# A change to a kernel

A Trainium2 kernel in raw Bass. Each change is traced through the code before it is run; then its result is given, and at the end why.

## The inputs

From the reference program:

~~~python
kernel_name = 'mk_vit_tower_cls_d1_tok_img512_r4_04ffef'
~~~

The reference program's inputs, by name, type and shape:

~~~text
x: float32 [64, 2, 104, 104]
cls_tok: float32 [1, 1, 128]
L0_tok_gamma: float32 [10, 104, 104]
L0_tok_beta: float32 [10, 104, 104]
L0_tok_W: float32 [128, 10, 8, 8]
L0_tok_b: float32 [128]
L0_attn_x_mark_enc: float32 [32, 128, 4]
L0_attn_x_dec: float32 [32, 64, 128]
L0_attn_x_mark_dec: float32 [32, 64, 4]
L0_attn_edge_index: int32 [2, 1024]
L0_attn_W1: float32 [1, 4]
L0_attn_b1: float32 [4]
L0_attn_W2: float32 [4, 4]
L0_attn_b2: float32 [4]
L0_attn_Wp: float32 [128, 640]
L0_attn_bp: float32 [128]
L0_ffn_ln_g: float32 [128]
L0_ffn_ln_b: float32 [128]
L0_ffn_Wq: float32 [128, 128]
L0_ffn_Wk: float32 [128, 128]
L0_ffn_Wv: float32 [128, 128]
L0_ffn_Wo: float32 [128, 128]
L0_ffn_qn_g: float32 [64]
L0_ffn_kn_g: float32 [64]
L0_ffn_gate_W: float32 [128, 8]
L0_ffn_gate_b: float32 [8]
L0_ffn_W1: float32 [8, 128, 512]
L0_ffn_b1: float32 [8, 512]
L0_ffn_W2: float32 [8, 512, 128]
L0_ffn_b2: float32 [8, 128]
~~~

## The kernel

This version passes the check below. Parts that the changes do not touch are left out, as marked.

~~~python
from contextlib import ExitStack
import concourse.bass as bass
from concourse import mybir
F32 = mybir.dt.float32
F16 = mybir.dt.float16
I32 = mybir.dt.int32
ALU = mybir.AluOpType
ACT = mybir.ActivationFunctionType
AX = mybir.AxisListType
B, C, S = 64, 2, 104
HP, PATCH = 4, 8
NP = S // PATCH
FRAME = S + 2 * HP
NG1 = FRAME // PATCH
SHIFTS = 5
D = 128
TOK = NP * NP + 1
NB = 4
G = B // NB
T = NB * TOK
TH = T // 2
QC = TOK // 2
TILES = T // QC
H, DH = 2, 64
E, FF = 8, 512
CH = FF // D
SLOTS = E * CH
GATE_PARTS = ((0, 1), (1, 4), (4, E))
LAG = 3
NHID, NPART = 3, 4
EPS_TOK, EPS_LN, EPS_L2 = 1e-7, 1e-5, 1e-12
EDGES = 1024
EK = EDGES // 128
STAGE = E * FF // 2
AREA = 23800
LN2_SLOTS = {"cast": 0, "hx": 1, "hx_lo": 2}
GATE_SLOTS = {"turn": 1, "turned": 0}
QK_SLOTS = {"q": 5, "k": 7, "sums": 9, "root0": 9, "root1": 9, "root2": 10, "wide": 12, "cast": 14, "kn": 13}
EARLY_SLOTS = {"fix0": 4, "fix1": 5, "fix2": 7, "fix3": 8, "tok_hi": 10, "mean": 16, "dev": 15, "sq": 17,
               "var": 19, "root0": 19, "root1": 19, "root2": 20, "cast": 23, "xn": 22, "xn_lo": 23, "edges": 27,
               "relu0": 27, "relu1": 28, "relu2": 29, "relu3": 30}
RSQRT_SEED = 0x5F3759DF
W_ROW = 8
MASKED = -1e30
COUNT = C * SHIFTS * S * S
KP = C * PATCH * PATCH
R1, R0 = 4, 4
COL_B1, COL_TB, COL_BP, COL_LNG, COL_LNB, COL_CLS, COL_QN, COL_KN = 0, 32, 33, 34, 35, 36, 37, 38
PACK_A = {"gamma": SHIFTS * NP * NP, "conv_w": SHIFTS * D}
PACK_B = {"beta": SHIFTS * NP * NP, "cols": 39, "scal": 28, "wp": 5 * D, "wv_t": D, "wo": D,
          "wqk": 2 * D, "gate_w": E, "gate_b": E, "b2": E}
def vit_tower(nc, cells1, cells0, pack_a, pack_b, edge, w1, w2, out):
    with ExitStack() as ctx:
        def sb(name, shape, dt=F32):
            return ctx.enter_context(nc.sbuf_tensor(name, shape, dt))
        def sem(name):
            return ctx.enter_context(nc.semaphore(name))
        bank = [ctx.enter_context(nc.psum_tensor(f"pair{i}", [128, 2, 512], F32)) for i in range(4)]
        hid_ps = bank[0:2]
        eo_ps = bank[2]
        fr_ps = bank[3]
        def flat(pair):
            return pair[:, :, :].rearrange("p b n -> p (b n)")
        def halves(ps):
            return ps[:, :, 0:TH]
        def two(ap):
            return ap.rearrange("p (b n) -> p b n", b=2)
# ... lines 68 to 90 left out
        head_m = sb("head_m", [128, 128])
# ... lines 92 to 103 left out
        eps = sb("eps", [128, 4])
        edge_i = sb("edge_i", [128, 2 * EK], I32)
        edge_f = sb("edge_f", [128, 2 * EK])
        deg = sb("deg", [128, 4])
        stat = sb("stat", [128, 8 * B])
        img = sb("img", [128, 2 * B])
        root_in, root, root_t = (sb(n, [QC, 6 * TILES]) for n in ("root_in", "root", "root_t"))
        ROOTS = {"qk": slice(0, 4 * TILES), "ln1": slice(4 * TILES, 5 * TILES), "ln2": slice(5 * TILES, 6 * TILES)}
        rq = root[:, 0:2 * TILES]
        mx = sb("mx", [QC, NB * 4])
        nbias = sb("nbias", [QC, NB * 4])
        sm = sb("sm", [QC, NB * 4])
        rs = sb("rs", [QC, NB * 4])
        lg = sb("lg", [QC, TILES * E])
        lge = sb("lge", [QC, TILES * E])
        gts = sb("gts", [QC, TILES * E])
        gm = sb("gm", [QC, TILES * 2])
        gt_t = sb("gt_t", [E, T])
        gate_dram = nc.dram_tensor("gate_scratch", (E, T), F32, kind="Internal").ap()
        at = [0]
        def take(n, whole=area):
            at[0] += n
            return whole[:, at[0] - n:at[0]]
        N1, N0 = NG1 * B, NP * B
        row1 = [take(N1) for _ in range(R1)]
        row0 = [take(N0) for _ in range(R0)]
        sq1 = [take(N1) for _ in range(2)]
        sum_x, sum_sq, rim_x, rim_sq = (take(N1) for _ in range(4))
        xg = [[take(N0) for _ in range(SHIFTS)] for _ in range(2)]
        assert at[0] <= AREA
        at[0] = 0
        oh = take(2 * EK * D // 2, stage_all).bitcast(F16)
        iota_f, adj_n, adj = (take(D, stage_all) for _ in range(3))
        assert at[0] <= STAGE
        at[0] = 0
        dev, sq, h1 = take(T), take(T), take(4 * T)
        sqk, fix = h1[:, 0:T], h1[:, T:T + NB * NP * NP]
        xh, qs, kb, sqq = (take(T) for _ in range(4))
# ... lines 142 to 176 left out
        q_ps, q_ready, k_ps, k_ready = map(sem, ("q_ps", "q_ready", "k_ps", "k_ready"))
        ss_ready, ss_ps, wide_ready, kn_ready = map(sem, ("ss_ready", "ss_ps", "wide_ready", "kn_ready"))
# ... lines 179 to 182 left out
        logit_ps, lg_step, lge_ready, gate_step = map(sem, ("logit_ps", "lg_step", "lge_ready", "gate_step"))
# ... lines 184 to 188 left out
        PREP_PE, PREP_ACT, PREP_DVE = 8, 9, 22
        def col(n):
            return cols[:, n:n + 1]
        def tokens(g):
            return two(ht[:, bass.ds(g * T, T)])
        SCORE = H * 3 * QC
        def score_at(h, c):
            return h * 3 * QC + c * QC, (c + 1) * QC
        def score_ps_at(b):
            return hid_ps[b // 2][0:QC, :, (b % 2) * 3 * QC:(b % 2 + 1) * 3 * QC]
        def hi_on_act(slot):
            return slot % CH > 0
        def his(g, slot):
            return g * (SLOTS - E) + len([n for n in range(slot) if hi_on_act(n)])
        def steps_in(slots, slot):
            return [step for step, n in slots.items() if n == slot]
        def conv_ps(p):
            return (fr_ps, eo_ps)[p % 2]
        block = ctx.enter_context(nc.Block())
        @block.sync
        def _(sp):
            def load1(a):
                if a >= R1:
                    sp.wait_ge(mul_done, SHIFTS * (a - R1 + 1))
                    sp.wait_ge(xsum_done, a - R1 + 2)
                    sp.wait_ge(xsq_done, a - R1 + 2)
                sp.dma_start(row1[a % R1], cells1[a]).then_inc(row1_in[a % R1], 16)
            def load0(p):
                if p >= R0:
                    sp.wait_ge(mul_done, SHIFTS * (p - R0 + 1))
                sp.dma_start(row0[p % R0], cells0[p]).then_inc(row0_in[p % R0], 16)
# ... lines 220 to 232 left out
            sp.dma_start(staged[1], w1[:, STAGE:2 * STAGE]).then_inc(w_in[1], 16)
            def gates(g, later=True):
                sp.wait_ge(gt_ready, g + 1)
                sp.dma_start(gate_dram, gt_t[:, :]).then_inc(gate_out, 16)
                sp.wait_ge(gate_out, 16 * (g + 1))
                if later:
                    sp.wait_ge(tmp_ready, g * E)
                for n, (e0, e1) in enumerate(GATE_PARTS):
                    sp.dma_start(gbc[:, e0 * T:e1 * T], gate_dram[e0:e1, :].rearrange("e t -> (e t)")
                                 .partition_broadcast(128)).then_inc(gate_in[n], 16)
            def store(g):
                sp.wait_ge(acc_step, E * (g + 1))
                sp.dma_start(out[:, bass.ds(g * T, T)], acc).then_inc(out_done, 16)
# ... lines 246 to 256 left out
        def _(pool):
            pool.memset(ident[:, :], 0.0).then_inc(pool_prep, 1)
            pool.memset(mask[:, :], 0.0).then_inc(pool_prep, 1)
            pool.memset(head_m[:, :], 0.0).then_inc(pool_prep, 1)
            pool.iota(iota_f, [[1, D]], base=0, channel_multiplier=0,
                      allow_small_or_imprecise_dtypes=True).then_inc(pool_prep, 1)
            pool.memset(mean_m[:, :], 1.0 / D).then_inc(pool_prep, 1)
            pool.memset(count_m[:, :], 1.0 / COUNT).then_inc(pool_prep, 1)
            for n, v in enumerate((EPS_TOK, EPS_LN, EPS_LN * EPS_LN, EPS_L2)):
                pool.memset(eps[:, n:n + 1], v).then_inc(pool_prep, 1)
            pool.wait_ge(pool_prep, 10)
            for h in range(H):
                pool.memset(head_m[h * DH:(h + 1) * DH, h * DH:(h + 1) * DH], 1.0).then_inc(pool_prep, 1)
            pool.wait_ge(pool_prep, 12)
            pool.affine_select(out=ident[:, :], in_=ident[:, :], compare_op=ALU.not_equal, fill=1.0,
# ... lines 272 to 279 left out
            for a in range(NG1):
# ... lines 281 to 284 left out
                else:
                    pool.wait_ge(xsum_done, a + 1)
                    pool.tensor_tensor(sum_x, sum_x, row1[a % R1], ALU.add).then_inc(xsum_done, 1)
            pool.tensor_tensor(rim_x, rim_x, row1[NP % R1], ALU.add).then_inc(xsum_done, 1)
            def tokens_lo(g):
                pool.wait_ge(tokh_ready, g + 1)
                pool.tensor_tensor(two(part_l), tokens(g), two(part_h), ALU.subtract).then_inc(tokl_ready, 1)
            tokens_lo(0)
            for i in range(2 * E):
# ... lines 294 to 296 left out
                w, src = slice((i % E) * FF, (i % E + 1) * FF), staged[part][:, first:first + FF]
                pool.tensor_copy(hi[:, w], src).then_inc(whi_done, 1)
                pool.wait_ge(whi_done, i + 1)
                pool.tensor_tensor(lo[:, w], src, hi[:, w], ALU.subtract).then_inc(wlo_done, 1)
            tokens_lo(1)
            def weigh(g, later=True, ahead=True):
                for e in range(E):
                    pool.wait_ge(tmp_ready, g * E + e + 1)
                    if e == 0:
                        if later:
                            pool.wait_ge(out_done, 16 * g)
                        pool.tensor_tensor(two(acc), two(tmp[0]), tokens(g), ALU.add).then_inc(acc_step, 1)
                    else:
                        pool.wait_ge(acc_step, g * E + e)
                        pool.tensor_tensor(acc, acc, tmp[e % 2], ALU.add).then_inc(acc_step, 1)
                        if e == 1 and ahead:
                            tokens_lo(g + 2)
# ... lines 314 to 319 left out
        def _(act):
            act.dma_start(packs["pack_a"][:, :], pack_a).then_inc(pack_a_in, 16)
            act.dma_start(edge_i[:, :], edge).then_inc(edge_in, 16)
            def prep_evac(p):
# ... lines 324 to 339 left out
                if p == 6:
# ... lines 341 to 343 left out
                    nc.scalar.activation(att_b[:, 3:4], hid_ps[0][:, 0, 256:257], ACT.Identity,
                                         scale=gq[:, 1:2]).then_inc(act_prep, 1)
            def squares(a):
                act.wait_ge(row1_in[a % R1], 16 * (a // R1 + 1))
                if a == 0:
                    nc.scalar.activation(sum_sq, row1[0], ACT.Square).then_inc(xsq_done, 1)
                    nc.scalar.activation(rim_sq, row1[0], ACT.Square).then_inc(xsq_done, 1)
                    return
                if a >= 3:
                    act.wait_ge(sqsum_done, a - 2)
                nc.scalar.activation(sq1[a % 2], row1[a % R1], ACT.Square).then_inc(xsq_done, 1)
            def tokens_out(p):
                act.wait_ge(conv_done, p + 1)
                dst = ht[:, :].rearrange("p (b t) -> p t b", t=TOK)[:, 1 + p * NP:1 + (p + 1) * NP, :]
                nc.scalar.activation(dst, flat(conv_ps(p))[:, 0:N0].rearrange("p (j b) -> p j b", b=B),
                                     ACT.Copy).then_inc(tok_done, 1)
            squares(0)
            for p in range(NP):
                squares(p + 1)
                if p:
                    tokens_out(p - 1)
                prep_evac(p)
            tokens_out(NP - 1)
            act.wait_ge(pack_b_in, 16)
            nc.scalar.activation(ht[:, :].rearrange("p (b t) -> p t b", t=TOK)[:, 0, :],
                                 col(COL_CLS).broadcast_to([128, B]), ACT.Copy).then_inc(tok_done, 1)
            act.wait_ge(stat_step, 15)
            nc.scalar.activation(stat[:, 5 * B:6 * B], stat[:, 4 * B:5 * B], ACT.Sqrt, bias=eps[:, 0:1]).then_inc(act_stat, 1)
            def var_evac(g, kind, ready, n, scale, at):
                act.wait_ge(ready, g + 1)
                nc.scalar.activation(root_in[:, ROOTS[kind]], fr_ps[0:QC, 0, 0:n], ACT.Identity,
                                     bias=eps[0:QC, at:at + 1], scale=scale).then_inc(var_out[kind], 1)
            def early(g, step):
                if step == "tok_hi":
                    act.wait_ge(fixed, NB * (g + 1))
                    nc.scalar.activation(two(part_h), tokens(g), ACT.Copy).then_inc(tokh_ready, 1)
                if step == "sq":
                    act.wait_ge(dev_ready, g + 1)
                    nc.scalar.activation(sq, dev, ACT.Square).then_inc(sq_ready, 1)
                if step == "var":
                    var_evac(g, "ln1", var_ps, TILES, 1.0, 1)
                if step[:4] == "relu":
                    c = int(step[4])
                    act.wait_ge(g_ps, g + 1)
                    nc.scalar.activation(two(h1[:, c * T:(c + 1) * T]), halves(fr_ps), ACT.Relu,
                                         bias=scal[:, 4 + c:5 + c], scale=scal[:, c:c + 1]).then_inc(h1_ready, 1)
            def graph(g, step):
                if step == "sq2":
                    act.wait_ge(dev2_ready, g + 1)
                    nc.scalar.activation(sq, dev, ACT.Square).then_inc(sq2_ready, 1)
                if step == "var2":
                    var_evac(g, "ln2", var2_ps, TILES, 1.0 + EPS_LN, 2)
            def queries_keys(g, step):
                if step == "q":
                    act.wait_ge(q_ps, g + 1)
                    nc.scalar.activation(two(sqq), halves(fr_ps), ACT.Square, bias=att_b[:, 0:1]).then_inc(ss_ready, 1)
                    nc.scalar.activation(two(qs), halves(fr_ps), ACT.Identity, bias=att_b[:, 3:4],
                                         scale=gq[:, 1:2]).then_inc(q_ready, 1)
                if step == "k":
                    act.wait_ge(k_ps, g + 1)
                    nc.scalar.activation(two(sqk), halves(fr_ps), ACT.Square, bias=att_b[:, 1:2]).then_inc(ss_ready, 1)
                    nc.scalar.activation(two(kb), halves(fr_ps), ACT.Identity, bias=att_b[:, 1:2]).then_inc(k_ready, 1)
                if step == "sums":
                    var_evac(g, "qk", ss_ps, 4 * TILES, 1.0, 3)
                if step == "wide":
                    act.wait_ge(root_ready["qk"], g + 1)
                    nc.scalar.activation(k_wide.rearrange("p (c d) -> p c d", d=DH),
                                         root[:, 2 * TILES:4 * TILES].unsqueeze(2).broadcast_to([QC, H * TILES, DH]),
                                         ACT.Copy).then_inc(wide_ready, 1)
            def values_evac(g, b, later):
                act.wait_ge(vp_ps, g * NB + b + 1)
                if b == 0 and later:
                    act.wait_ge(tmp_ready, g * E - 1)
                nc.scalar.activation(vp[:, b * 512:(b + 1) * 512], hid_ps[b // 2][0:QC, b % 2, :],
                                     ACT.Copy).then_inc(vp_ready, 1)
            def exps(g, b):
                act.wait_ge(nb_ready, g * (NB // 2) + b // 2 + 1)
                for c in range(2):
                    for h in range(H):
                        n = 4 * b + 2 * c + h
                        o0, w = score_at(h, c)
                        nc.scalar.activation(probs[:, b * SCORE + o0:b * SCORE + o0 + w],
                                             score_ps_at(b)[:, h, c * QC:c * QC + w], ACT.Exp,
                                             bias=nbias[:, n:n + 1], scale=rq[:, n:n + 1],
                                             accum_out=sm[:, n:n + 1]).then_inc(exp_ready, 1)
            def y_evac(g, j):
                act.wait_ge(pv_ps, NB * g + 2 * (j + 1))
                nc.scalar.activation(y32[:, j * TH:(j + 1) * TH], hid_ps[0][:, j, 0:TH], ACT.Identity,
                                     bias=att_b[:, 2:3]).then_inc(y_ready, 1)
            def attention(g, later, ahead):
                for b in range(NB):
                    values_evac(g, b, later)
                for b in range(NB):
                    exps(g, b)
                y_evac(g, 0)
                if ahead:
                    graph(g + 1, "sq2")
                y_evac(g, 1)
                if ahead:
                    graph(g + 1, "var2")
                act.wait_ge(lg_step, 3 * (g + 1))
                nc.scalar.activation(lge[:, :], lg[:, :], ACT.Exp).then_inc(lge_ready, 1)
            def experts(g, slot):
                n = g * SLOTS + slot
                act.wait_ge(hid_ps_ready, n + 1)
                if slot >= NHID:
                    act.wait_ge(hlo_ready, n - NHID + 1)
                nc.scalar.activation(two(hid[slot % NHID]), halves(hid_ps[slot % 2]), ACT.Gelu_apprx_tanh,
                                     bias=col(COL_B1 + slot)).then_inc(hid_ready, 1)
                if hi_on_act(slot):
                    if slot >= NPART:
                        act.wait_ge(chunk_used, n - NPART + 1)
                    nc.scalar.activation(two(hh[slot % NPART]), halves(hid_ps[slot % 2]), ACT.Gelu_apprx_tanh,
                                         bias=col(COL_B1 + slot)).then_inc(hhi_act, 1)
            def ffn(g, ahead):
                for slot in range(SLOTS):
                    experts(g, slot)
                    for step in steps_in(LN2_SLOTS, slot):
                        graph(g + 1, step)
                    for step in steps_in(QK_SLOTS, slot):
                        queries_keys(g + 1, step)
                    if ahead:
                        for step in steps_in(EARLY_SLOTS, slot):
                            early(g + 2, step)
# ... lines 468 to 486 left out
        def _(pe):
            mm, tr = nc.tensor.matmul, nc.tensor.transpose
            pe.wait_ge(pack_a_in, 16)
            def prepare(p):
                if p == 1:
# ... lines 492 to 499 left out
                    for k in range(EK):
                        mm(hid_ps[1][:, 0, 0:D], oh[:, (EK + k) * D:(EK + k + 1) * D], oh[:, k * D:(k + 1) * D],
                           start=(k == 0), stop=False)
                    mm(hid_ps[1][:, 0, 0:D], ident16[:, :], ident16[:, :], start=False, stop=True).then_inc(pe_prep, 1)
                if p == 2:
                    pe.wait_ge(dve_prep, 3)
# ... lines 506 to 509 left out
                if p == 4:
                    pe.wait_ge(act_prep, 4)
                    mm(hid_ps[1][:, 0, :], adj, wp_t[:, D:5 * D], start=True, stop=True).then_inc(pe_prep, 1)
                    for k in range(4):
                        mm(hid_ps[0][:, 0, D:D + 1], wp_t[:, (k + 1) * D:(k + 2) * D], scal[:, 24 + k:25 + k],
# ... lines 515 to 519 left out
                if p == 5:
                    pe.wait_ge(act_prep, 7)
                    mm(hid_ps[0][:, 0, 2 * D:2 * D + 1], wqk_s[:, 0:D], col(COL_LNB), start=True, stop=True)
                    mm(hid_ps[0][:, 0, 2 * D + 1:2 * D + 2], wqk_s[:, D:2 * D], col(COL_LNB), start=True, stop=True).then_inc(pe_prep, 1)
                    for h in range(H):
                        last = mm(hid_ps[0][:, 0, 2 * D + 2:2 * D + 3], wvo[:, h * D:(h + 1) * D], col(COL_LNB),
                                  start=(h == 0), stop=(h == H - 1))
                    last.then_inc(pe_prep, 1)
            def conv(p):
                if p >= 2:
                    pe.wait_ge(tok_done, p - 1)
                for s in range(SHIFTS):
                    pe.wait_ge(mul_done, SHIFTS * p + s + 1)
                    for a, b in ((0, 512), (512, N0)):
                        last = mm(flat(conv_ps(p))[:, a:b], conv_w[:, s * D:(s + 1) * D], xg[p % 2][s][:, a:b],
                                  start=(s == 0), stop=(s == SHIFTS - 1))
                last.then_inc(conv_done, 1)
# ... lines 537 to 539 left out
            pe.wait_ge(stat_step, 11)
            mm(hid_ps[0][:, 0, 0:2 * B], count_m[:, :], stat[:, 0:2 * B], start=True, stop=True).then_inc(pe_stat, 1)
            pe.wait_ge(tok_done, NP + 1)
            def both(lhs, rhs, start=True, stop=True):
                for j in range(2):
                    last = mm(fr_ps[:, j, 0:TH], lhs, rhs[:, j, :], start=start, stop=stop)
                return last
            def of_xn(w_hi, w_lo, stop=True):
                both(w_hi, two(part_h), stop=False)
                both(w_hi, two(part_l), start=False, stop=False)
                return both(w_lo, two(part_h), start=False, stop=stop)
            def means(src):
                for t in range(TILES):
                    last = mm(fr_ps[0:QC, 0, t:t + 1], src[:, t * QC:(t + 1) * QC], mean_m[:, 0:1],
                              start=True, stop=True)
                return last
            def cast_roots(g, kind):
                if kind == "qk":
                    pe.wait_ge(wide_ready, g + 1)
                else:
                    pe.wait_ge(root_ready[kind], g + 1)
                for t in range(TILES):
                    if kind == "qk":
                        rows = k_wide[:, t * 128:(t + 1) * 128]
                    else:
                        c = ROOTS[kind].start + t
                        rows = root[:, c:c + 1].broadcast_to([QC, 128])
                    last = tr(fr_ps[:, t // NB, (t % NB) * QC:(t % NB + 1) * QC], rows, ident[0:QC, 0:QC])
                last.then_inc(root_cast[kind], 1)
            def early(g, step, later=True):
                if step == "mean":
                    pe.wait_ge(tokl_ready, g + 1)
                    if later:
                        pe.wait_ge(kn_ready, g)
                    both(mean_16[:, :], two(part_h), stop=False)
                    both(mean_16[:, :], two(part_l), start=False).then_inc(mean_ps, 1)
                if step == "var":
                    pe.wait_ge(sq_ready, g + 1)
                    means(sq).then_inc(var_ps, 1)
                if step == "cast":
                    cast_roots(g, "ln1")
                if step == "edges":
                    pe.wait_ge(xnl_ready, g + 1)
                    of_xn(adj_h[:, :], adj_l[:, :]).then_inc(g_ps, 1)
            def graph(g, step):
                if step == "plain":
                    pe.wait_ge(h1_ready, 4 * (g + 1))
                    of_xn(plain_h[:, :], plain_l[:, :], stop=False)
                if step in range(4):
                    last = both(gcn_m[:, step * D:(step + 1) * D], two(h1[:, step * T:(step + 1) * T]),
                                start=False, stop=(step == 3))
                    if step == 3:
                        last.then_inc(gcn_ps, 1)
                if step == "mean2":
                    pe.wait_ge(h2_ready, g + 1)
                    both(mean_m[:, :], tokens(g)).then_inc(mean2_ps, 1)
                if step == "var2":
                    pe.wait_ge(sq2_ready, g + 1)
                    means(sq).then_inc(var2_ps, 1)
                if step == "cast":
                    cast_roots(g, "ln2")
            def of_hx(c):
                both(wqk_h[:, c:c + D], two(xh_h), stop=False)
                both(wqk_h[:, c:c + D], two(xh_l), start=False, stop=False)
                return both(wqk_l[:, c:c + D], two(xh_h), start=False)
            def queries_keys(g, step):
                if step == "q":
                    pe.wait_ge(hxl_ready, g + 1)
                    of_hx(0).then_inc(q_ps, 1)
                if step == "k":
                    pe.wait_ge(q_ready, g + 1)
                    of_hx(D).then_inc(k_ps, 1)
                if step == "sums":
                    pe.wait_ge(k_ready, g + 1)
                    pe.wait_ge(ss_ready, 2 * (g + 1))
                    for n, src in enumerate((sqq, sqk)):
                        for t in range(TILES):
                            c = 2 * (n * TILES + t)
                            last = mm(fr_ps[0:QC, 0, c:c + 2], src[:, t * QC:(t + 1) * QC],
                                      head_m[:, 0:DH + 1:DH], start=True, stop=True)
                    last.then_inc(ss_ps, 1)
                if step == "cast":
                    cast_roots(g, "qk")
            def values(g, b, later):
                if b == 0 and later:
                    pe.wait_ge(hhi_act, his(g, 0) - 1)
                if b == 2 and later:
                    pe.wait_ge(hhi_act, his(g, 0))
                for k in range(2):
                    t = 2 * b + k
                    for n, (x_part, w_part) in enumerate(((xh_h, wvo_h), (xh_l, wvo_h), (xh_h, wvo_l))):
                        last = mm(hid_ps[b // 2][0:QC, b % 2, k * H * D:(k + 1) * H * D],
                                  x_part[:, t * QC:(t + 1) * QC], w_part[:, :], start=(n == 0), stop=(n == 2))
                last.then_inc(vp_ps, 1)
            def scores(g, m):
                if m == 0:
# ... lines 636 to 650 left out
            def turn_probs(g, b, later):
                pe.wait_ge(p_ready, g * NB + b + 1)
                if b >= 2:
                    pe.wait_ge(pt_ready, g * NB + b - 1)
                elif later:
                    pe.wait_ge(tmp_ready, g * E)
                for n in range(3 * H):
                    last = tr(eo_ps[0:QC, b % 2, n * QC:(n + 1) * QC],
                              probs[:, b * SCORE + n * QC:b * SCORE + (n + 1) * QC], ident[0:QC, 0:QC])
                last.then_inc(pt_ps, 1)
            def weigh(g, b):
                pe.wait_ge(pt_ready, g * NB + b + 1)
                for k in range(2):
                    for h in range(H):
                        v0 = b * 512 + k * H * D + h * D
                        p0 = h * 3 * QC + k * TOK
                        y0 = (b % 2) * TOK
                        last = mm(hid_ps[0][:, b // 2, y0 + k * QC:y0 + TOK], vp[:, v0:v0 + D],
                                  pt[b % 2][0:QC, p0:p0 + TOK - k * QC],
                                  start=(k == 0 and h == 0), stop=(k == 1 and h == H - 1))
                last.then_inc(pv_ps, 1)
            def gates(g, step):
                if step == "turn":
                    pe.wait_ge(gate_step, 3 * (g + 1))
                    for t in range(TILES):
                        b, m = t // NB, t % NB
                        last = tr(eo_ps[0:E, b, m * QC:(m + 1) * QC], gts[:, t * E:(t + 1) * E], ident[0:QC, 0:QC])
                    last.then_inc(gt_ps, 1)
            def attention(g, later, ahead):
                def graph_of(*steps):
                    if ahead:
                        for step in steps:
                            graph(g + 1, step)
                for b in range(LAG if later else 0, NB):
                    values(g, b, later)
                scores(g, 0)
                graph_of("plain", 0)
                scores(g, 1)
                graph_of(1, 2)
                turn_probs(g, 0, later)
                turn_probs(g, 1, later)
                graph_of(3)
                weigh(g, 0)
                turn_probs(g, 2, later)
                weigh(g, 1)
                turn_probs(g, 3, later)
                graph_of("mean2")
                weigh(g, 2)
                weigh(g, 3)
                graph_of("var2")
                pe.wait_ge(y_ready, 2 * (g + 1))
                pe.wait_ge(pt_ready, NB * (g + 1))
                for t in range(TILES):
                    last = mm(eo_ps[0:QC, 0, t * E:(t + 1) * E], y32[:, t * QC:(t + 1) * QC], gate_ws,
                              start=True, stop=True)
                last.then_inc(logit_ps, 1)
            def experts_in(g, slot):
                n = g * SLOTS + slot
                if slot == 0:
                    pe.wait_ge(yl_ready, 2 * (g + 1))
                elif slot >= 2 and hi_on_act(slot - 2):
                    pe.wait_ge(hhi_act, his(g, slot - 1))
                elif slot >= 2:
                    pe.wait_ge(hid_ready, n - 1)
                w = slice(slot * D, (slot + 1) * D)
# ... lines 716 to 720 left out
            def experts_out(g, m):
# ... lines 722 to 736 left out
                last.then_inc(chunk_used, 1)
            def ffn(g, ahead):
                for slot in range(SLOTS + LAG):
                    if slot < SLOTS:
# ... lines 741 to 779 left out
        def _(dve):
            v = nc.vector
            def prepare(p):
# ... lines 783 to 790 left out
                if p == 2:
                    dve.wait_ge(pe_prep, 2)
                    v.tensor_reduce(deg[:, 0:1], hid_ps[1][:, 0, 0:D], AX.X, ALU.add).then_inc(dve_prep, 1)
                    dve.wait_ge(act_prep, 3)
                    v.reciprocal(deg[:, 2:3], deg[:, 1:2]).then_inc(dve_prep, 1)
                    dve.wait_ge(dve_prep, 2)
                    v.tensor_scalar(adj_n, hid_ps[1][:, 0, 0:D], deg[:, 2:3], None, ALU.mult).then_inc(dve_prep, 1)
                if p == 3:
                    dve.wait_ge(pe_prep, 3)
                    v.tensor_scalar(adj_t[:, :], hid_ps[1][:, 1, 0:D], deg[:, 2:3], None, ALU.mult).then_inc(dve_prep, 1)
                if p == 5:
                    dve.wait_ge(pe_prep, 5)
                    for k in range(4):
                        src = hid_ps[1][:, 0, k * D:(k + 1) * D]
                        for c in range(4):
                            dst, w = gcn_m[:, c * D:(c + 1) * D], scal[:, 8 + 4 * c + k:9 + 4 * c + k]
                            if k == 0:
                                v.tensor_scalar(dst, src, w, None, ALU.mult).then_inc(dve_prep, 1)
                            else:
                                dve.wait_ge(dve_prep, 4 + 4 * (k - 1) + c + 1)
                                v.scalar_tensor_tensor(dst, src, w, dst, ALU.mult, ALU.add).then_inc(dve_prep, 1)
                    dve.wait_ge(act_prep, 7)
                    for n, (src, hi, lo) in enumerate((
# ... lines 814 to 823 left out
            def square_sum(a):
                dve.wait_ge(xsq_done, a + 2)
                if a >= 2:
                    dve.wait_ge(sqsum_done, a - 1)
                v.tensor_tensor(sum_sq, sum_sq, sq1[a % 2], ALU.add).then_inc(sqsum_done, 1)
                if a == NP:
                    v.tensor_tensor(rim_sq, rim_sq, sq1[a % 2], ALU.add).then_inc(sqsum_done, 1)
# ... lines 831 to 872 left out
            v.scalar_tensor_tensor(img[:, B:2 * B], stat[:, 2 * B:3 * B], -1.0, img[:, 0:B],
                                   ALU.mult, ALU.mult).then_inc(stat_step, 1)
            dve.wait_ge(stat_step, 17)
            dve.wait_ge(act_prep, PREP_ACT)
            dve.wait_ge(tok_done, NP + 1)
            dve.wait_ge(conv_done, NP)
            def roots(g, kind, n):
                x, y, t = (buf[:, ROOTS[kind]] for buf in (root_in, root, root_t))
                if n == 0:
                    dve.wait_ge(var_out[kind], g + 1)
                    v.tensor_scalar(y.bitcast(I32), x.bitcast(I32), -0.5, float(RSQRT_SEED),
                                    ALU.mult, ALU.add).then_inc(root_step[kind], 1)
                dve.wait_ge(root_step[kind], 9 * g + 3 * n + 1)
                v.scalar_tensor_tensor(t, y, -0.5, y, ALU.mult, ALU.mult).then_inc(root_step[kind], 1)
                dve.wait_ge(root_step[kind], 9 * g + 3 * n + 2)
                v.tensor_tensor(t, t, x, ALU.mult).then_inc(root_step[kind], 1)
                dve.wait_ge(root_step[kind], 9 * g + 3 * n + 3)
                v.scalar_tensor_tensor(y, t, 1.5, y, ALU.add, ALU.mult).then_inc(
                    root_step[kind] if n < 2 else root_ready[kind], 1)
            def early(g, step):
                if step[:3] == "fix":
                    b = int(step[3])
                    fix_b, h_b = fix[:, b * NP * NP:(b + 1) * NP * NP], ht[:, bass.ds(g * T + (b * TOK + 1), NP * NP)]
                    v.scalar_tensor_tensor(fix_b, conv_u[:, :], img[:, bass.ds(g * NB + (B + b), 1)], conv_b[:, :],
                                           ALU.mult, ALU.add).then_inc(fix_step, 1)
                    dve.wait_ge(fix_step, NB * g + (b + 1))
                    v.scalar_tensor_tensor(h_b, h_b, img[:, bass.ds(g * NB + b, 1)], fix_b,
                                           ALU.mult, ALU.add).then_inc(fixed, 1)
                if step == "dev":
                    dve.wait_ge(mean_ps, g + 1)
                    v.tensor_tensor(two(dev), tokens(g), halves(fr_ps), ALU.subtract).then_inc(dev_ready, 1)
                if step[:4] == "root":
                    roots(g, "ln1", int(step[4]))
                if step == "xn":
                    dve.wait_ge(root_cast["ln1"], g + 1)
                    v.tensor_tensor(two(dev), two(dev), halves(fr_ps), ALU.mult).then_inc(xn_ready, 1)
                    dve.wait_ge(xn_ready, g + 1)
                    v.tensor_copy(part_h, dev).then_inc(xnh_ready, 1)
                if step == "xn_lo":
                    dve.wait_ge(xnh_ready, g + 1)
                    v.tensor_tensor(part_l, dev, part_h, ALU.subtract).then_inc(xnl_ready, 1)
            def graph(g, step):
                if step == "h2":
                    dve.wait_ge(gcn_ps, g + 1)
                    v.scalar_tensor_tensor(tokens(g), halves(fr_ps), gcn_c[:, 0:1], tokens(g),
                                           ALU.add, ALU.add).then_inc(h2_ready, 1)
                if step == "dev2":
                    dve.wait_ge(mean2_ps, g + 1)
                    dve.wait_ge(h2_ready, g + 1)
                    v.tensor_tensor(two(dev), tokens(g), halves(fr_ps), ALU.subtract).then_inc(dev2_ready, 1)
                if step == "roots2":
                    for n in range(3):
                        roots(g, "ln2", n)
                if step == "hx":
                    dve.wait_ge(root_cast["ln2"], g + 1)
                    v.scalar_tensor_tensor(two(xh), two(dev), col(COL_LNG), halves(fr_ps),
                                           ALU.mult, ALU.mult).then_inc(hx_ready, 1)
                    dve.wait_ge(hx_ready, g + 1)
                    v.tensor_copy(xh_h, xh).then_inc(hxh_ready, 1)
                if step == "hx_lo":
                    dve.wait_ge(hxh_ready, g + 1)
                    v.tensor_tensor(xh_l, xh, xh_h, ALU.subtract).then_inc(hxl_ready, 1)
            def queries_keys(g, step):
                if step[:4] == "root":
                    roots(g, "qk", int(step[4]))
                if step == "kn":
                    dve.wait_ge(root_cast["qk"], g + 1)
                    v.tensor_tensor(two(kb), two(kb), halves(fr_ps), ALU.mult).then_inc(kn_ready, 1)
            def maxima(g, m):
                dve.wait_ge(score_ps, g * (NB // 2) + m + 1)
                mx4 = mx[:, 8 * m:8 * m + 8].rearrange("p (i c h) -> p c i h", c=2, h=H)
                ps = hid_ps[m][0:QC, :, 0:2 * 3 * QC].rearrange("p h (i n) -> p i h n", i=2)
                for c in range(2):
                    v.tensor_reduce(mx4[:, c], ps[:, :, :, c * QC:(2 * c + 1) * QC],
                                    AX.X, ALU.max).then_inc(max_ready, 1)
                dve.wait_ge(max_ready, 2 * (g * (NB // 2) + m + 1))
                v.scalar_tensor_tensor(nbias[:, 8 * m:8 * m + 8], mx[:, 8 * m:8 * m + 8], -1.0,
                                       rq[:, 8 * m:8 * m + 8], ALU.mult, ALU.mult).then_inc(nb_ready, 1)
            def normalise(g, b):
                dve.wait_ge(exp_ready, 4 * (g * NB + b + 1))
                v.reciprocal(rs[:, 4 * b:4 * b + 4], sm[:, 4 * b:4 * b + 4]).then_inc(rs_ready, 1)
                dve.wait_ge(rs_ready, g * NB + b + 1)
                for c in range(2):
                    for h in range(H):
                        o0, w = score_at(h, c)
                        p = probs[:, b * SCORE + o0:b * SCORE + o0 + w]
                        n = 4 * b + 2 * c + h
                        last = v.tensor_scalar(p, p, rs[:, n:n + 1], None, ALU.mult)
                last.then_inc(p_ready, 1)
            def turned(g, b):
                dve.wait_ge(pt_ps, g * NB + b + 1)
                if b >= 2:
                    dve.wait_ge(pv_ps, g * NB + b - 1)
                v.tensor_copy(pt[b % 2][0:QC, :], eo_ps[0:QC, b % 2, 0:SCORE]).then_inc(pt_ready, 1)
            def y_parts(g, j):
                half = slice(j * TH, (j + 1) * TH)
                dve.wait_ge(y_ready, 2 * g + j + 1)
                v.tensor_copy(yh[:, half], y32[:, half]).then_inc(yh_ready, 1)
                dve.wait_ge(yh_ready, 2 * g + j + 1)
                v.tensor_tensor(yl[:, half], y32[:, half], yh[:, half], ALU.subtract).then_inc(yl_ready, 1)
            def attention(g, later, ahead):
                maxima(g, 0)
                maxima(g, 1)
                normalise(g, 0)
                normalise(g, 1)
                turned(g, 0)
                normalise(g, 2)
                turned(g, 1)
                normalise(g, 3)
                if ahead:
                    graph(g + 1, "h2")
                turned(g, 2)
                turned(g, 3)
                y_parts(g, 0)
                if ahead:
                    graph(g + 1, "dev2")
                y_parts(g, 1)
                dve.wait_ge(logit_ps, g + 1)
                lg3 = lg[:, :].rearrange("p (t e) -> p t e", e=E)
                v.tensor_tensor(lg3, eo_ps[0:QC, 0, 0:TILES * E].rearrange("p (t e) -> p t e", e=E),
                                gate_bs.unsqueeze(1).broadcast_to([QC, TILES, E]), ALU.add).then_inc(lg_step, 1)
                dve.wait_ge(lg_step, 3 * g + 1)
                v.tensor_reduce(gm[:, 0:TILES], lg3, AX.X, ALU.max).then_inc(lg_step, 1)
                dve.wait_ge(lg_step, 3 * g + 2)
                v.tensor_tensor(lg3, lg3, gm[:, 0:TILES].unsqueeze(2).broadcast_to([QC, TILES, E]),
                                ALU.subtract).then_inc(lg_step, 1)
                if ahead:
                    roots(g + 1, "ln2", 0)
                dve.wait_ge(lge_ready, g + 1)
                lge3 = lge[:, :].rearrange("p (t e) -> p t e", e=E)
                v.tensor_reduce(gm[:, TILES:2 * TILES], lge3, AX.X, ALU.add).then_inc(gate_step, 1)
                dve.wait_ge(gate_step, 3 * g + 1)
                v.reciprocal(gm[:, 0:TILES], gm[:, TILES:2 * TILES]).then_inc(gate_step, 1)
                dve.wait_ge(gate_step, 3 * g + 2)
                v.tensor_tensor(gts[:, :].rearrange("p (t e) -> p t e", e=E), lge3,
                                gm[:, 0:TILES].unsqueeze(2).broadcast_to([QC, TILES, E]),
                                ALU.mult).then_inc(gate_step, 1)
                if ahead:
                    roots(g + 1, "ln2", 1)
                    roots(g + 1, "ln2", 2)
            def gates(g, step, later):
                if step == "turned":
                    dve.wait_ge(gt_ps, g + 1)
                    if later:
                        dve.wait_ge(gate_out, 16 * g)
                    v.tensor_copy(two(gt_t[:, :]), halves(eo_ps)[0:E]).then_inc(gt_ready, 1)
            def experts(g, slot):
                n = g * SLOTS + slot
                dve.wait_ge(hid_ready, n + 1)
                if slot >= NPART:
                    dve.wait_ge(chunk_used, n - NPART + 1)
                if hi_on_act(slot):
                    dve.wait_ge(hhi_act, his(g, slot + 1))
                else:
                    v.tensor_copy(hh[slot % NPART], hid[slot % NHID]).then_inc(hhi_dve, 1)
                    dve.wait_ge(hhi_dve, g * E + slot // CH + 1)
                v.tensor_tensor(hl[slot % NPART], hid[slot % NHID], hh[slot % NPART], ALU.subtract).then_inc(hlo_ready, 1)
            def weigh(g, e):
                dve.wait_ge(half_used, g * E + e + 1)
                part = [n for n, (e0, e1) in enumerate(GATE_PARTS) if e0 <= e < e1][0]
                dve.wait_ge(gate_in[part], 16 * (g + 1))
                if e >= 2:
                    dve.wait_ge(acc_step, g * E + e - 1)
                for j, done in enumerate((half_ready, tmp_ready)):
                    if j:
                        dve.wait_ge(chunk_used, g * SLOTS + (e + 1) * CH)
                    v.scalar_tensor_tensor(tmp[e % 2][:, j * TH:(j + 1) * TH], eo_ps[:, j, 0:TH], b2_s[:, e:e + 1],
                                           gbc[:, e * T + j * TH:e * T + (j + 1) * TH], ALU.add, ALU.mult).then_inc(done, 1)
            def expert_slot(g, slot):
                if slot >= LAG and (slot - LAG) % CH == CH - 1:
                    weigh(g, (slot - LAG) // CH)
                if slot < SLOTS:
                    experts(g, slot)
            def ffn(g, successor=True, ahead=True, later=True):
                for slot in range(SLOTS + LAG):
                    expert_slot(g, slot)
# ... lines 1049 to 1076 left out
def kernel(**inputs):
# ... lines 1078 to 1080 left out
    def a(name):
        return np.asarray(inputs[name])
    def pack(layout, parts):
        for name, n in layout.items():
            assert parts[name].shape == (128, n), name
        return np.ascontiguousarray(np.concatenate([parts[name] for name in layout], axis=1))
# ... lines 1087 to 1090 left out
    def patches(v):
        return v.reshape(SHIFTS, C, NP, PATCH, NP, PATCH).transpose(1, 3, 5, 0, 2, 4).reshape(KP, -1)
    vectors = [a("L0_ffn_b1").reshape(-1, D), a("L0_tok_b"), a("L0_attn_bp"), a("L0_ffn_ln_g"), a("L0_ffn_ln_b"),
               a("cls_tok").reshape(1, D), np.tile(a("L0_ffn_qn_g"), H), np.tile(a("L0_ffn_kn_g"), H)]
# ... lines 1095 to 1098 left out
    pack_b = pack(PACK_B, {
        "beta": patches(a("L0_tok_beta")),
        "cols": np.concatenate([v.reshape(-1, D) for v in vectors]).T,
        "scal": np.tile(np.concatenate(scalars), (128, 1)),
        "wp": a("L0_attn_Wp").reshape(D, D, 5).transpose(1, 2, 0).reshape(D, -1),
        "wv_t": a("L0_ffn_Wv").T, "wo": a("L0_ffn_Wo"), "wqk": np.concatenate([a("L0_ffn_Wq"), a("L0_ffn_Wk")], axis=1),
        "gate_w": a("L0_ffn_gate_W"), "gate_b": np.tile(a("L0_ffn_gate_b"), (128, 1)),
# ... lines 1106 to 1112 left out
    args = [nc.dram_tensor(n, v.shape, mybir.dt.from_np(v.dtype), kind="ExternalInput").ap() for n, v in arrays.items()]
    args.append(nc.dram_tensor("tower_out", (D, B * TOK), F32, kind="ExternalOutput").ap())
# ... lines 1115 to 1118 left out
~~~

## The check

Each version is built for the chip and then run in the instruction-level simulator with its race detector on. The run must end, and the outputs must be finite and agree with the reference within bounds. A version can fail by a data race, a semaphore race, a deadlock, NaN or inf, wrong values, a read of memory that it has not written, or a refusal by the build. The simulator fills memory that was never written with NaN and refuses most reads of bytes that still belong to an earlier tile.

## Change 1, to the kernel above

~~~diff
--- before.py
+++ after.py
@@ -33,12 +33,14 @@
 EK = EDGES // 128
 STAGE = E * FF // 2
 AREA = 23800
-LN2_SLOTS = {"cast": 0, "hx": 1, "hx_lo": 2}
-GATE_SLOTS = {"turn": 1, "turned": 0}
-QK_SLOTS = {"q": 5, "k": 7, "sums": 9, "root0": 9, "root1": 9, "root2": 10, "wide": 12, "cast": 14, "kn": 13}
-EARLY_SLOTS = {"fix0": 4, "fix1": 5, "fix2": 7, "fix3": 8, "tok_hi": 10, "mean": 16, "dev": 15, "sq": 17,
-               "var": 19, "root0": 19, "root1": 19, "root2": 20, "cast": 23, "xn": 22, "xn_lo": 23, "edges": 27,
-               "relu0": 27, "relu1": 28, "relu2": 29, "relu3": 30}
+LN2_SLOTS = {"var2": 1, "roots2": 1, "cast": 4, "hx": 3, "hx_lo": 4}
+GATE_SLOTS = {"turn": 2, "turned": 0}
+QK_SLOTS = {"q": 7, "sums_q": 9, "k": 9, "sums_k": 11, "root0": 11, "root1": 11, "root2": 12, "wide": 14,
+            "cast": 16, "kn": 15}
+EARLY_SLOTS = {"fix0": 5, "fix1": 6, "fix2": 8, "fix3": 9, "tok_hi": 11, "mean": 18, "dev": 17, "sq": 19,
+               "var": 21, "root0": 21, "root1": 21, "root2": 22, "cast": 25, "xn": 24, "xn_lo": 25, "edges": 28,
+               "relu0": 28, "relu1": 29, "relu2": 30, "relu3": 31}
+SUMS_AT = T // 2
 RSQRT_SEED = 0x5F3759DF
 W_ROW = 8
 MASKED = -1e30
@@ -118,6 +120,7 @@
         lge = sb("lge", [QC, TILES * E])
         gts = sb("gts", [QC, TILES * E])
         gm = sb("gm", [QC, TILES * 2])
+        primer = sb("primer", [1, 1])
         gt_t = sb("gt_t", [E, T])
         gate_dram = nc.dram_tensor("gate_scratch", (E, T), F32, kind="Internal").ap()
         at = [0]
@@ -369,9 +372,9 @@
                                  col(COL_CLS).broadcast_to([128, B]), ACT.Copy).then_inc(tok_done, 1)
             act.wait_ge(stat_step, 15)
             nc.scalar.activation(stat[:, 5 * B:6 * B], stat[:, 4 * B:5 * B], ACT.Sqrt, bias=eps[:, 0:1]).then_inc(act_stat, 1)
-            def var_evac(g, kind, ready, n, scale, at):
+            def var_evac(g, kind, ready, n, scale, at, first=0):
                 act.wait_ge(ready, g + 1)
-                nc.scalar.activation(root_in[:, ROOTS[kind]], fr_ps[0:QC, 0, 0:n], ACT.Identity,
+                nc.scalar.activation(root_in[:, ROOTS[kind]], fr_ps[0:QC, 0, first:first + n], ACT.Identity,
                                      bias=eps[0:QC, at:at + 1], scale=scale).then_inc(var_out[kind], 1)
             def early(g, step):
                 if step == "tok_hi":
@@ -403,8 +406,8 @@
                     act.wait_ge(k_ps, g + 1)
                     nc.scalar.activation(two(sqk), halves(fr_ps), ACT.Square, bias=att_b[:, 1:2]).then_inc(ss_ready, 1)
                     nc.scalar.activation(two(kb), halves(fr_ps), ACT.Identity, bias=att_b[:, 1:2]).then_inc(k_ready, 1)
-                if step == "sums":
-                    var_evac(g, "qk", ss_ps, 4 * TILES, 1.0, 3)
+                if step == "sums_k":
+                    var_evac(g, "qk", ss_ps, 4 * TILES, 1.0, 3, SUMS_AT)
                 if step == "wide":
                     act.wait_ge(root_ready["qk"], g + 1)
                     nc.scalar.activation(k_wide.rearrange("p (c d) -> p c d", d=DH),
@@ -435,14 +438,13 @@
                     values_evac(g, b, later)
                 for b in range(NB):
                     exps(g, b)
+                nc.scalar.activation(primer[:, :], eps[0:1, 0:1], ACT.Gelu_apprx_tanh)
                 y_evac(g, 0)
+                y_evac(g, 1)
                 if ahead:
                     graph(g + 1, "sq2")
-                y_evac(g, 1)
-                if ahead:
-                    graph(g + 1, "var2")
                 act.wait_ge(lg_step, 3 * (g + 1))
-                nc.scalar.activation(lge[:, :], lg[:, :], ACT.Exp).then_inc(lge_ready, 1)
+                nc.scalar.activation(lge[:, :], lg[:, :], ACT.Tanh, scale=0.5).then_inc(lge_ready, 1)
             def experts(g, slot):
                 n = g * SLOTS + slot
                 act.wait_ge(hid_ps_ready, n + 1)
@@ -603,21 +605,25 @@
                 both(wqk_h[:, c:c + D], two(xh_l), start=False, stop=False)
                 return both(wqk_l[:, c:c + D], two(xh_h), start=False)
             def queries_keys(g, step):
+                def sums(n, src):
+                    for t in range(TILES):
+                        c = SUMS_AT + 2 * (n * TILES + t)
+                        last = mm(fr_ps[0:QC, 0, c:c + 2], src[:, t * QC:(t + 1) * QC],
+                                  head_m[:, 0:DH + 1:DH], start=True, stop=True)
+                    return last
                 if step == "q":
                     pe.wait_ge(hxl_ready, g + 1)
                     of_hx(0).then_inc(q_ps, 1)
+                if step == "sums_q":
+                    pe.wait_ge(ss_ready, 2 * g + 1)
+                    pe.wait_ge(q_ready, g + 1)
+                    sums(0, sqq)
                 if step == "k":
-                    pe.wait_ge(q_ready, g + 1)
                     of_hx(D).then_inc(k_ps, 1)
-                if step == "sums":
+                if step == "sums_k":
                     pe.wait_ge(k_ready, g + 1)
                     pe.wait_ge(ss_ready, 2 * (g + 1))
-                    for n, src in enumerate((sqq, sqk)):
-                        for t in range(TILES):
-                            c = 2 * (n * TILES + t)
-                            last = mm(fr_ps[0:QC, 0, c:c + 2], src[:, t * QC:(t + 1) * QC],
-                                      head_m[:, 0:DH + 1:DH], start=True, stop=True)
-                    last.then_inc(ss_ps, 1)
+                    sums(1, sqk).then_inc(ss_ps, 1)
                 if step == "cast":
                     cast_roots(g, "qk")
             def values(g, b, later):
@@ -671,7 +677,7 @@
                 last.then_inc(pv_ps, 1)
             def gates(g, step):
                 if step == "turn":
-                    pe.wait_ge(gate_step, 3 * (g + 1))
+                    pe.wait_ge(gate_step, 6 * (g + 1))
                     for t in range(TILES):
                         b, m = t // NB, t % NB
                         last = tr(eo_ps[0:E, b, m * QC:(m + 1) * QC], gts[:, t * E:(t + 1) * E], ident[0:QC, 0:QC])
@@ -694,10 +700,9 @@
                 turn_probs(g, 2, later)
                 weigh(g, 1)
                 turn_probs(g, 3, later)
-                graph_of("mean2")
                 weigh(g, 2)
                 weigh(g, 3)
-                graph_of("var2")
+                graph_of("mean2")
                 pe.wait_ge(y_ready, 2 * (g + 1))
                 pe.wait_ge(pt_ready, NB * (g + 1))
                 for t in range(TILES):
@@ -984,9 +989,9 @@
                 turned(g, 2)
                 turned(g, 3)
                 y_parts(g, 0)
+                y_parts(g, 1)
                 if ahead:
                     graph(g + 1, "dev2")
-                y_parts(g, 1)
                 dve.wait_ge(logit_ps, g + 1)
                 lg3 = lg[:, :].rearrange("p (t e) -> p t e", e=E)
                 v.tensor_tensor(lg3, eo_ps[0:QC, 0, 0:TILES * E].rearrange("p (t e) -> p t e", e=E),
@@ -996,20 +1001,21 @@
                 dve.wait_ge(lg_step, 3 * g + 2)
                 v.tensor_tensor(lg3, lg3, gm[:, 0:TILES].unsqueeze(2).broadcast_to([QC, TILES, E]),
                                 ALU.subtract).then_inc(lg_step, 1)
-                if ahead:
-                    roots(g + 1, "ln2", 0)
                 dve.wait_ge(lge_ready, g + 1)
                 lge3 = lge[:, :].rearrange("p (t e) -> p t e", e=E)
+                v.tensor_scalar(lg[:, :], lge[:, :], -1.0, 1.0, ALU.mult, ALU.add).then_inc(gate_step, 1)
+                dve.wait_ge(gate_step, 6 * g + 1)
+                v.reciprocal(lg[:, :], lg[:, :]).then_inc(gate_step, 1)
+                dve.wait_ge(gate_step, 6 * g + 2)
+                v.scalar_tensor_tensor(lge[:, :], lge[:, :], 1.0, lg[:, :], ALU.add, ALU.mult).then_inc(gate_step, 1)
+                dve.wait_ge(gate_step, 6 * g + 3)
                 v.tensor_reduce(gm[:, TILES:2 * TILES], lge3, AX.X, ALU.add).then_inc(gate_step, 1)
-                dve.wait_ge(gate_step, 3 * g + 1)
+                dve.wait_ge(gate_step, 6 * g + 4)
                 v.reciprocal(gm[:, 0:TILES], gm[:, TILES:2 * TILES]).then_inc(gate_step, 1)
-                dve.wait_ge(gate_step, 3 * g + 2)
+                dve.wait_ge(gate_step, 6 * g + 5)
                 v.tensor_tensor(gts[:, :].rearrange("p (t e) -> p t e", e=E), lge3,
                                 gm[:, 0:TILES].unsqueeze(2).broadcast_to([QC, TILES, E]),
                                 ALU.mult).then_inc(gate_step, 1)
-                if ahead:
-                    roots(g + 1, "ln2", 1)
-                    roots(g + 1, "ln2", 2)
             def gates(g, step, later):
                 if step == "turned":
                     dve.wait_ge(gt_ps, g + 1)
~~~

### Trace

1. Hunks in order.
- Slot tables: `LN2_SLOTS` gains "var2" and "roots2" at 1, with cast 4, hx 3, hx_lo 4. "turn" moves to 2. `QK_SLOTS` splits "sums" into "sums_q" 9 and "sums_k" 11. Most early steps move one to two slots later. `SUMS_AT = T // 2`.
- `primer`, a [1,1] fp32 SBUF tensor.
- `var_evac` gains `first`, a column offset in `fr_ps` bank 0. ACT "sums" becomes "sums_k" with `SUMS_AT`.
- ACT attention: a Gelu into `primer`; `y_evac(1)` before sq2; var2 removed; Exp on `lg` becomes Tanh with scale 0.5.
- PE `queries_keys`: sums in two parts; "k" loses `pe.wait_ge(q_ready, g + 1)`.
- PE "turn" waits for 6(g+1); mean2 after the last `weigh`; var2 removed from attention.
- DVE: `y_parts(1)` before dev2; the ln2 roots leave attention; three new gate operations, `gate_step` 6 per group.

2. Sizes. NP=13, TOK=170, T=680, TH=340, QC=85, TILES=8, SLOTS=32, LAG=3. `SUMS_AT`=340. "sums_q" writes bank 0 columns 340..355, "sums_k" 356..371, and `var_evac` reads 340..371, which is 4*TILES=32 columns below 512. q, k and the casts use `halves`, columns 0..339, so the sums are not overwritten. `primer` is 4 bytes a partition.

3. Does the k matmul's start destroy the q sums waiting at 340..355? The Trainium skill's PSUM page states that a first matmul clears has_written bits over the bank, not data, and that unwritten bytes stay readable. No later matmul accumulates onto 340..355, so cleared bits there do not matter. The data survives until ACT reads it.

4. Does "k" overwrite `fr_ps` while ACT still reads q? The removed wait now stands in "sums_q": `pe.wait_ge(ss_ready, 2 * g + 1)` and `pe.wait_ge(q_ready, g + 1)`. Both are in slot 9, and `steps_in` walks the dict, where sums_q precedes k. PE issues MATMULs in program order, so k follows both waits. For g=1, `ss_ready` 3 needs group 0's two squares and group 1's q square. Group 1's k square cannot supply that count, because ACT waits `k_ps` first. That covers `sqq`, `qs` and both banks.

5. Is "sums_k" ordered with the k evacuation? It waits `k_ready` g+1 and `ss_ready` 2(g+1), so ACT has finished with bank 0 when columns 356..371 are written. `ss_ps` comes on the last sums matmul; PE completes matmuls in order, so it covers the q sums as well. ACT's "sums_k" waits `ss_ps`, then root0..2 (11, 11, 12), wide (14) and cast (16) chain through `var_out`, `root_ready` and `wide_ready`. The qk cast therefore cannot overwrite the sums before they are read.

6. ln2 chain. mean2 waits `h2_ready`, so DVE has finished reading gcn from `fr_ps`. dev2 waits `mean2_ps`. sq2 waits `dev2_ready`. PE var2 in slot 1 waits `sq2_ready`, which follows dev2's read of the bank. ACT var2 waits `var2_ps`; roots2 waits `var_out`; cast in slot 4 waits `root_ready`. hx waits `root_cast`, and q in slot 7 waits `hxl_ready`. Every reuse of `fr_ps` is closed by a wait. Root counts: three passes give 9 steps a group, matching `9 * g + 3 * n + 1`.

7. Can hx at DVE slot 3 wait for ever for PE's cast at slot 4? PE at slot 4 needs expert input for slot 4, whose guard is ACT's result of slot 2, and expert output 1, which can only need `hlo_ready` from DVE slots up to 1. Of DVE, ACT's expert 3 needs only hl of slot 0. DVE's experts precede the step, so no cycle appears. kn 15/cast 16, dev 17/mean 18 and xn 24/cast 25 have the same lead: PE slot s handles output s-3. "turned" at DVE slot 0 waits for PE slot 2, where experts_in(2) needs `hid_ready` of slot 0 from ACT, not DVE. The inner guards of experts_out are left out and not used here.

8. Pool at e=1 blocks in `tokens_lo(g + 2)` until ACT tok_hi at slot 11. It has already raised `acc_step` to 2 of the group, so DVE's weigh for e=2 (wait 1) and e=3 (wait 2) pass. e=4 runs at DVE slot 22. The fixes are at 5, 6, 8, 9, so tok_hi's `fixed` wait is met. Edges at 28 and relu0..3 at 28..31 fit in the 32 slots. `fix` lies in h1 from column T on and `sqk` in columns 0..T-1: no overlap.

9. Attention reorder. ACT does y_evac(0), y_evac(1), sq2. y_evac(1) needs `pv_ps` 4(g+1), from PE's weigh(3), which precedes mean2. DVE does h2 before turned(2), and its `gcn_ps` comes from PE before weigh(0). y_parts(1) needs only y_evac(1). dev2 then meets mean2, sq2 follows, and the logits wait `y_ready` alone beside `pt_ready`. No cycle. y_evac(0) reads `hid_ps[0]` bank 0 while PE fills bank 1: different banks.

10. Gate arithmetic. With x ≤ 0 after the max subtraction, t = tanh(x/2) is in [-1,0]. The DVE forms 1-t in [1,2], its reciprocal, then (t+1) times it, which equals exp(x). No division by zero arises; cancellation near t=-1 costs about 1e-7 absolute for negligible gates, while the maximum gives exactly 1. The Trainium skill lists tanh with a 4 ULP budget, tighter than exp's.

11. Gate ordering. `lg` is overwritten by DVE after `lge_ready`, so ACT's read is complete. Each dependent DVE operation waits on its own step: 6g+1 to 6g+5, and the last makes 6g+6, which PE "turn" awaits. For g=1 the waits run 7..11 and PE waits 12. A stale count cannot satisfy them, since group 0 stops at 6. The reciprocal over `gm[:, 0:TILES]` follows the subtract that read it, since `lge_ready` depends on `lg_step` 3. The next group's Tanh write of `lge` follows `lg_step`, reached through PE's turn and logits, after gts is finished.

12. `primer`: ACT reads `eps[0:1, 0:1]`, written by pool before ACT's earlier uses of `eps` (Sqrt bias). Nothing reads `primer`. Its output has no semaphore, but the ACT queue is FIFO and y_evac's increments follow, leading back through `lg_step`, so the rewrite in the next group is behind it. Both operands are SBUF, [1,1], legal for ScalarE.

13. Aliases. `sq` is next written by the early square at 19, behind var2's read through the ln2 and qk chains; `dev` at 17 follows hx on DVE. hx overwrites `xh_h` at slot 3 after PE's values of g in attention, since PE's slot-4 cast stands behind those matmuls.

14. Group 0's prologue calls are in left-out lines, as are the PE and DVE ffn calls. The dict order (var2, roots2, cast, hx; q, sums_q, k, sums_k, ..., cast, kn) is a valid execution order, but whether the prologue walks the dicts cannot be seen, so no fault is derived from it.

15. No printed line gives a race, cycle or wrong value. The riskiest new access is k's write over `fr_ps` after its own wait was dropped; `pe.wait_ge(q_ready, g + 1)` in "sums_q", issued first in the same slot, closes it. The remaining doubt is the unseen prologue. The forecast is a pass.

Verdict before the run: it passes the check (chance of passing: 80 in 100).

### Result

The version passed the check. It also gave the right result on a Trainium2 chip.

## Why change 1 passed

A near version failed with a data race:

~~~text
PsumBankConflict: PSUM bank conflict (core 0): PE WRITE(pair3) and the earlier Activation READ(pair3) both use PSUM bank 6, partitions 0-31, and nothing orders them: the earlier instruction is Activation instruction #52 and engine PE is only synchronized with Activation instructions through #51.
Prior Instruction I-561 : ACT Activation out=[dt.float32@area_set+4760:[[23800, 128], [1, 680]]] in=[dt.float32@pair3_set:[[1024, 128], [512, 2], [1, 340]], dt.float32@att_b_set+3:[[4, 128], [1, 1]], dt.float32@gq_set+1:[[2, 128], [1, 1]], 0] func=ActivationFunctionType.Identity  update:S[q_ready]++1
[cut]
~~~

From that version to this one:

~~~diff
--- before.py
+++ after.py
@@ -617,9 +617,10 @@
                 if step == "sums_q":
                     pe.wait_ge(ss_ready, 2 * g + 1)
+                    pe.wait_ge(q_ready, g + 1)
                     sums(0, sqq)
                 if step == "k":
-                    pe.wait_ge(q_ready, g + 1)
                     of_hx(D).then_inc(k_ps, 1)
                 if step == "sums_k":
+                    pe.wait_ge(k_ready, g + 1)
                     pe.wait_ge(ss_ready, 2 * (g + 1))
                     sums(1, sqk).then_inc(ss_ps, 1)
~~~

The easiest place to break was the split of the head sums. In the near version "sums_q" waits only for `ss_ready` at `2 * g + 1`, which ACT raises after squaring q. ACT then issues a second read of the same `halves(fr_ps)`, the Identity into `qs` that raises `q_ready`. PE could therefore write the q sums into columns 340..355 of `fr_ps` bank 0 while that read was still running.

The message shows this shape: a PE write to pair3, bank 6, against ACT instruction #52, the Identity updating `q_ready`, with PE synchronized only through #51. The PE instruction is cut from the message; it is likely the first matmul of `sums(0, sqq)`, since the near version's "k" still waits `q_ready`. Different columns do not help: the Trainium skill's PSUM page guards by bank and quadrant, not by address.

In this version `pe.wait_ge(q_ready, g + 1)` stands in "sums_q" before the sums. "k" follows them on PE in slot 9, so the one wait also covers it. "sums_k" has the matching `pe.wait_ge(k_ready, g + 1)` for ACT's Identity into `kb`; what its absence alone would do is not run.

The trace in hindsight. The forecast was right. Steps 4 and 5 decided it: they rest on `q_ready` and `k_ready`, the waits the near version lacked before its sums. Step 15 is narrower than the real risk: it calls the riskiest access "k's write over `fr_ps` after its own wait was dropped", but the near version failed with k's wait still in place, so the exposed write was likely the q sums, which come first. Step 4's "That covers `sqq`, `qs` and both banks" includes it without naming it.

Step 14 left the group 0 prologue open; the pass settles that the complete version runs in the simulator and gives the right result on the chip. Step 7 set aside the omitted guards of `experts_out`; the pass shows no deadlock there.

To carry over. When a matmul is moved earlier into spare columns of a PSUM bank, check that it waits for the last read of that bank by another engine, not just for the read that produced its own operand; disjoint columns do not keep the two apart.
